# A change to a kernel

A Trainium2 kernel in raw Bass. Each change is traced through the code before it is run; then its result is given, and at the end why.

## The inputs

From the reference program:

~~~python
kernel_name = 'mk_xattn_ffn_d2_seqx_r4_3d6e2e'
~~~

The reference program's inputs, by name, type and shape:

~~~text
x: float32 [16, 256, 256]
ctx_1024: float32 [16, 256, 256]
mask_SxS2_ik1: int32 [256, 256]
L0_xattn_Wq: float32 [16, 256, 16]
L0_xattn_bq: float32 [16, 16]
L0_xattn_Wk: float32 [16, 256, 16]
L0_xattn_bk: float32 [16, 16]
L0_xattn_Wv: float32 [16, 256, 16]
L0_xattn_bv: float32 [16, 16]
L0_xattn_pos_k: float32 [129, 16]
L0_xattn_pos_v: float32 [129, 16]
L0_xattn_W_fc: float32 [256, 256]
L0_xattn_b_fc: float32 [256]
L0_ffn_w_gate: float32 [768, 256]
L0_ffn_w_up: float32 [768, 256]
L0_ffn_w_down: float32 [256, 768]
L1_xattn_Wv: float32 [256, 256]
L1_xattn_Wk: float32 [256, 256]
L1_xattn_Wq: float32 [256, 256]
L1_xattn_Wout: float32 [256, 256]
L1_ffn_gate_w: float32 [8, 256]
L1_ffn_experts_gate_up: float32 [8, 704, 256]
L1_ffn_experts_down: float32 [8, 256, 352]
L1_ffn_shared_gate_w: float32 [704, 256]
L1_ffn_shared_up_w: float32 [704, 256]
L1_ffn_shared_down_w: float32 [256, 704]
L1_ffn_shared_expert_gate_w: float32 [1, 256]
~~~

## The kernel

This version passes the check below. Parts that the changes do not touch are left out, as marked.

~~~python
from contextlib import ExitStack
import concourse.bass as bass
from concourse import mybir
ALU = mybir.AluOpType
ACT = mybir.ActivationFunctionType
F32 = mybir.dt.float32
F16 = mybir.dt.float16
I32 = mybir.dt.int32
X = mybir.AxisListType.X
ABSMAX = bass.bass_isa.ReduceOp.absmax
P = 128
B, S, D = 16, 256, 256
H, DH = 16, 16
K = 64
KT = D // P
NT = B * S // P
SC = 512
NS = B * S // SC
TS = SC // P
# ... lines 20 to 22 left out
IN = 8
GN = S // IN
GC = 4
NC = GN // GC
NB2 = 2 * NC
# ... lines 28 to 35 left out
HI, LO = 0, 1
SPLIT = ((HI, HI), (HI, LO), (LO, HI))
W_UP = 64.0
A_UP = 1024.0
def tokens(ap):
    return ap.rearrange("b s d -> (b s) d").rearrange("(t p) d -> p t d", p=P)
def build(nc, a, out):
    with ExitStack() as ctx:
        def sb(name, shape, dt=F32, stack=ctx):
            return stack.enter_context(nc.sbuf_tensor(name, shape, dt))
        semaphores = {}
        def sem(name):
            if name not in semaphores:
                semaphores[name] = ctx.enter_context(nc.semaphore(name))
            return semaphores[name]
        def dram(name, shape, dt=F32):
            return nc.dram_tensor(name, shape, dt, kind="Internal").ap()
        x_sb = sb("x_sb", [P, NT, D])
        ident = sb("ident", [P, P])
# ... lines 55 to 61 left out
        psum = ctx.enter_context(nc.psum_tensor("psum", [P, 8, 512], F32))
# ... lines 63 to 66 left out
        h_dr = dram("h_dr", [B, H * DH, S])
# ... lines 68 to 73 left out
        def phase_barrier(eng, k):
            eng.drain().then_inc(phase_end, 1)
            eng.wait_ge(phase_end, ENGINES * (k + 1))
            eng.sem_inc(phase_begun, 1)
        apart = {}
        def wait_apart(eng, semaphore, value):
            if eng not in apart:
                apart[eng] = sem(f"apart_{len(apart)}")
            eng.wait_ge(semaphore, value)
            eng.sem_inc(apart[eng], 1)
# ... lines 84 to 102 left out
        def projections(n, wq_ap, wk_ap, wv_ap, bq_ap=None, bk_ap=None, bv_ap=None):
            biased = bq_ap is not None
            xn_ready, ctx_loaded, w_loaded = sem("xn_ready"), sem("ctx_loaded"), sem("w_loaded")
# ... lines 106 to 109 left out
            w_ps, w_sb_done, bq_scaled = sem("w_ps"), sem("w_sb_done"), sem("bq_scaled")
            q_hi, k_hi = sem("q_hi"), sem("k_hi")
            w_hi, xt_hi, ct_hi = sem("w_hi"), sem("xt_hi"), sem("ct_hi")
# ... lines 113 to 180 left out
            def tensor(pe, t):
# ... lines 182 to 189 left out
                pe.wait_ge(w_loaded, 16 * n_w)
                if not biased:
# ... lines 192 to 196 left out
                    ins.then_inc(w_ps, 1)
# ... lines 198 to 228 left out
            def scalar(act, t):
                if biased:
                    act.wait_ge(w_loaded, 16 * n_w)
                    nc.scalar.mul(t["bqk"][:, 0, :], t["bqk"][:, 0, :], SCALE).then_inc(bq_scaled, 1)
                    act.wait_ge(bq_scaled, 1)
                    ins = nc.scalar.mul(t["w"][HI][:, :, :, :], t["w_raw"][:, :, :, :], W_UP)
                else:
                    act.wait_ge(w_ps, 1)
                    ins = nc.scalar.mul(t["w"][HI][:, :, :, :].rearrange("p i k n -> p (i k) n"), psum[:, 0:6, 0:D], W_UP)
                ins.then_inc(w_hi, 1)
                act.sem_inc(k_hi, 1)
                def evacuate(whole, high, which, scale, done):
                    for dst in (whole, high):
                        for hh in range(2):
                            src = psum[:, 4 + hh, :]
# ... lines 244 to 264 left out
            def vector(dve, t):
                dve.wait_ge(w_hi, 1)
                raw = t["w_raw"][:, :, :, :].rearrange("p i k n -> p (i k) n") if biased else psum[:, 0:6, 0:D]
                hi, lo = (w[:, :, :, :].rearrange("p i k n -> p (i k) n") for w in t["w"])
                nc.vector.scalar_tensor_tensor(lo, raw, W_UP, hi, ALU.mult, ALU.subtract).then_inc(w_sb_done, 1)
                if biased:
                    dve.wait_ge(w_loaded, 16 * n_w)
                dve.sem_inc(k_out, 1)
                dve.sem_inc(v_out, 1)
# ... lines 274 to 279 left out
                def low_part(name, b0, high, n, done):
                    dve.wait_ge(high, n)
                    nc.vector.tensor_tensor(t[name][LO][:, :, :], psum[:, b0:b0 + 2, :], t[name][HI][:, :, :],
                                            ALU.subtract).then_inc(done, 1)
# ... lines 284 to 308 left out
        def relative_tables():
# ... lines 310 to 313 left out
            lo = S - 1 - K
            hi = S - 1 + K
# ... lines 316 to 326 left out
            def gpsimd(pool, t):
                nc.gpsimd.memset(t["up"][:, :], W_UP).then_inc(up_set, 1)
                pool.wait_ge(up_set, 1)
                pool.wait_ge(tables_loaded, 16 * (2 * IN + 2))
# ... lines 331 to 346 left out
            def sync(sp, t):
# ... lines 348 to 350 left out
                sp.dma_start(extv_dr[lo:hi + 1, :], pv).then_inc(ext_written, 16)
                sp.dma_start(extv_dr[0:lo, :], pv[0:1, :].broadcast_to((lo, DH))).then_inc(ext_written, 16)
                sp.dma_start(extv_dr[hi + 1:2 * S, :],
                             pv[2 * K:2 * K + 1, :].broadcast_to((2 * S - hi - 1, DH))).then_inc(ext_written, 16)
# ... lines 355 to 370 left out
            def vector(dve, t):
# ... lines 372 to 379 left out
                for part in (HI, LO):
                    ext, src = t["extk"][part], t["pkp"][part]
                    nc.vector.tensor_copy(ext[:, lo:hi + 1], src[:, :])
                    nc.vector.tensor_copy(ext[:, 0:lo], src[:, 0:1].broadcast_to((DH, lo)))
                    ins = nc.vector.tensor_copy(ext[:, hi + 1:2 * S],
# ... lines 385 to 391 stand in the diff
            KR = len(SPLIT) * 2 * DH
            mask_loaded = sem("mask_loaded")
            qd_ready, v_padded, s_ps = sem("qd_ready"), sem("v_padded"), sem("s_ps")
            masked, max_done, exp_done = sem("masked"), sem("max_done"), sem("exp_done")
# ... lines 396 to 402 stand in the diff
                        if not isinstance(it, int) or 0 <= it * NB2 + n - lag < NIT * NB2:
                            f(it, n - lag)
                for n in range(LAG):
                    round_(0, n)
                with eng.Fori(0, NIT - 1, 1) as it:
                    for n in range(LAG, LAG + NB2):
                        round_(it, n)
                for n in range(LAG, LAG + NB2):
# ... lines 411 to 417 stand in the diff
                            for i in range(2)]
                t = {"v": [sb(f"v_b{n_}_{i}", [P, 2, D], stack=stack) for i in range(2)],
                     "vz": parts("v_parts_b", [P, 2, D] if relative else [P, 2, H, 32]),
                     "negmax": sb(f"negmax{n_}", [P, 2, GC], stack=stack),
                     "sums": sb(f"sums{n_}", [P, 2, GC], stack=stack),
# ... lines 423 to 435 stand in the diff
                    t["r"] = [sb(f"rel_heads{n_}_{i}", [P, H, GN], stack=stack) for i in range(2)]
# ... lines 437 to 442 stand in the diff
            def sync(sp, t):
                v_t = v_dr.rearrange("(b t p) d -> p b t d", p=P, t=2)
                h_t = h_dr.rearrange("b (t p) s -> p b t s", p=P)
                r_t = r_dr.rearrange("b (h d) (i g) -> d b h i g", h=H, i=IN)
                if relative:
                    q_t = q0_dr.rearrange("b (t p) s e -> p b t (s e)", p=P)
                    q2_t = q0_dr.rearrange("b (h d) (i g) e -> d b h i (g e)", h=H, i=IN)
# ... lines 450 to 454 left out
                def load(b, bb):
# ... lines 456 to 465 left out
                    else:
                        for k, (pq, pk) in enumerate(SPLIT):
# ... lines 468 to 470 left out
                                sp.dma_start(t["k"][bb][rows, :, :], k_t[pk][:, b, e]).then_inc(done, 16)
                if not relative:
# ... lines 473 to 499 stand in the diff
                    for vz in t["vz"]:
                        for i in (HI, LO):
# ... lines 502 to 506 left out
                pool.sem_inc(v_done, NB2)
                def q_blocks(it, n):
                    bb, c, buf = n // NC % 2, n % NC, n % 2
                    if c == 0:
                        pool.wait_ge(in_loaded[bb], 16 * in_dmas * (it + n // NB2 + 1))
                    pool.wait_ge(s_ps, it * NB2 + n + 1)
                    for i in (HI, LO):
                        for hh in range(2):
                            out_ = t["qd"][buf][i][:, hh * 256:(hh + 1) * 256].rearrange("p (g h i) -> p g h i", g=GC, h=8)
                            src = t["q"][bb][:, hh, :, i].rearrange("p (i g) -> p g i", g=GN)[:, GC * c:GC * (c + 1), :]
# ... lines 517 to 520 left out
                        src = t["q2"][bb][:, :, GC * c:GC * (c + 1), i].rearrange("p h g -> p g h")
# ... lines 522 to 525 left out
                def scale(it, n):
                    pool.wait_ge(recip_done, it * NB2 + n + 1)
# ... lines 528 to 530 left out
                def low_v(it, n):
# ... lines 532 to 534 left out
                    pool.wait_ge(v_hi, it * 2 + n // NC + 1)
# ... lines 536 to 538 left out
                    else:
                        for kt in range(2):
                            for h2 in range(2):
                                (hi, lo) = (z[:, kt, :, :].rearrange("p (j e) c -> p j e c", e=2)
                                            [:, :, h2, h2 * DH:(h2 + 1) * DH] for z in t["vz"][bb])
                                src = t["v"][bb][:, kt, :].rearrange("p (j e d) -> p j e d", e=2, d=DH)[:, :, h2, :]
                                ins = nc.gpsimd.tensor_tensor(lo, src, hi, ALU.subtract)
                    ins.then_inc(v_padded, 1)
# ... lines 547 to 552 stand in the diff
                    bb, c, buf = n // NC % 2, n % NC, n % 2
                    if c == 0:
                        pe.wait_ge(in_loaded[bb], 16 * in_dmas * (it + n // NB2 + 1))
                    if relative:
                        pe.wait_ge(qd_ready, it * NB2 + n + 1)
                    if n >= 2:
                        pe.wait_ge(exp_done if relative else masked, it * NB2 + n - 1)
                    for g in range(GC):
                        s_g = psum[:, buf * 2 + g // 2, (g % 2) * S:(g % 2 + 1) * S]
                        if relative:
                            off = GN - 1 - (GC * c + g)
                            for k, (pq, pk) in enumerate(SPLIT):
                                nc.tensor.matmul(s_g, t["qd2"][buf][pq][:, g * P:(g + 1) * P],
                                                 tables["kw"][pk][:, off:off + S], start=(k == 0), stop=False,
                                                 skip_group_check=True)
# ... lines 568 to 577 left out
                def transposes(it, n):
                    pe.wait_ge(w_ready, it * NB2 + n + 1)
                    for kt in range(2):
                        pe.wait_ge(wt_lo, 2 * (it * NB2 + n) + kt + 1)
                        for g in range(GC):
                            ins = nc.tensor.transpose(psum[:, 4 + kt, g * P:(g + 1) * P],
                                                      t["w"][n % NW][:, g, kt * P:(kt + 1) * P], ident[:, :])
                        ins.then_inc(t_ps, 1)
                def values(it, n):
                    bb, c = n // NC % 2, n % NC
                    if c == 0:
# ... lines 589 to 594 stand in the diff
                            for kt in range(2):
                                for k, (pv, pw) in enumerate(SPLIT):
                                    for j in range(4):
                                        pair = hh * 4 + j
                                        rhs = wt[pw][:, kt, :].rearrange("p (g c) -> p g c", g=GC)[
                                            :, :, pair * 2 * IN:(pair + 1) * 2 * IN]
# ... lines 601 to 611 left out
                    else:
                        for kt in range(2):
                            for k, (pv, pw) in enumerate(SPLIT):
                                for e in range(2):
                                    j = (c // 2 + 2 * e) % 4
                                    ins = nc.tensor.matmul(psum[32 * j:32 * j + 32, 6 + e, 0:S],
                                                           t["vz"][bb][pv][:, kt, NC * e + c, :],
                                                           wt[pw][:, kt, e * S:(e + 1) * S],
                                                           start=(c % 2 == 0 and kt == 0 and k == 0),
# ... lines 621 to 630 stand in the diff
                    bb = n // NC % 2
                    act.wait_ge(in_loaded[bb], 16 * in_dmas * (it + n // NB2 + 1))
                    act.wait_ge(v_done, it * NB2 + NC * (n // NC + 1))
                    if relative:
                        ins = nc.scalar.copy(t["vz"][bb][HI][:, :, :], t["v"][bb][:, :, :])
                    else:
                        for kt in range(2):
                            for h2 in range(2):
                                dst = t["vz"][bb][HI][:, kt, :, :].rearrange("p (j e) c -> p j e c", e=2)
                                src = t["v"][bb][:, kt, :].rearrange("p (j e d) -> p j e d", e=2, d=DH)
                                ins = nc.scalar.copy(dst[:, :, h2, h2 * DH:(h2 + 1) * DH], src[:, :, h2, :])
                    ins.then_inc(v_hi, 1)
                def exps(it, n):
                    act.wait_ge(max_done, it * NB2 + n + 1)
                    for g in range(GC):
                        if relative:
                            src = psum[:, (n % 2) * 2 + g // 2, (g % 2) * S:(g % 2 + 1) * S]
                        else:
                            src = t["ms"][n % 2][:, g // 2, (g % 2) * S:(g % 2 + 1) * S]
# ... lines 650 to 653 left out
                def scale(it, n):
                    act.wait_ge(recip_done, it * NB2 + n + 1)
                    for g in range(GC):
                        w = t["w"][n % NW][:, g, :]
                        ins = nc.scalar.mul(w, w, t["recip"][:, n % 2, g:g + 1])
                    ins.then_inc(w_ready, 1)
                def evacuate(it, n):
                    act.wait_ge(v_done, it * NB2 + NB2 + n - 1)
# ... lines 662 to 668 stand in the diff
                if not relative:
# ... lines 670 to 675 stand in the diff
                    nc.vector.tensor_reduce(t["parity"][:, :], block[:, :].rearrange("p (j e) -> p e j", e=2), X, ALU.add
                                            ).then_inc(parity_set, 1)
                    dve.wait_ge(parity_set, 1)
                    nc.vector.tensor_scalar(t["parity"][:, :], t["parity"][:, :], 1.0 / A_UP, None, ALU.mult
                                            ).then_inc(parity_set, 1)
                    dve.wait_ge(parity_set, 2)
                def maxima(it, n):
                    if relative:
                        dve.wait_ge(s_ps, it * NB2 + n + 3)
                    else:
                        if n >= 2:
                            dve.wait_ge(exp_done, it * NB2 + n - 1)
                        wait_apart(dve, s_ps, it * NB2 + n + 3)
                    src = psum[:, (n % 2) * 2:(n % 2) * 2 + 2, :]
                    if not relative:
                        nc.vector.copy_predicated(t["ms"][n % 2][:, :, :],
                                                  t["mask"][:, :, :].rearrange("p t k -> p (t k)").unsqueeze(1)
                                                  .broadcast_to((P, 2, 2 * S)), src).then_inc(masked, 1)
                        dve.wait_ge(masked, it * NB2 + n + 1)
                        src = t["ms"][n % 2][:, :, :]
# ... lines 696 to 698 left out
                def reciprocals(it, n):
                    dve.wait_ge(exp_done, it * NB2 + n + 1)
                    nc.vector.reciprocal(t["recip"][:, n % 2, :], t["sums"][:, n % 2, :]).then_inc(recip_done, 1)
                def evacuate(it, n):
                    for kt in range(2):
                        dve.wait_ge(wt_hi, 2 * (it * NB2 + n) + kt + 1)
                        nc.vector.scalar_tensor_tensor(t["wt"][n % 2][LO][:, kt, :], psum[:, 4 + kt, :], A_UP,
                                                       t["wt"][n % 2][HI][:, kt, :], ALU.mult, ALU.subtract
                                                       ).then_inc(wt_lo, 1)
# ... lines 708 to 714 stand in the diff
                        even, odd = (psum[:, 6, 0:128].rearrange("p (t g e i) -> p t g e i", t=2, g=GC, e=2)[:, :, :, e, :]
                                     for e in range(2))
                        xv = t["xv"][:, :].rearrange("p (t g i) -> p t g i", t=2, g=GC)
                        nc.vector.tensor_scalar(xv, odd, t["parity"][:, 1:2], None, ALU.mult)
                        nc.vector.scalar_tensor_tensor(
                            t["xm"][:, :].rearrange("p (m i) -> p m i", i=IN),
                            psum[:, 7, :].rearrange("p (m i) -> p m i", i=IN), 1.0 / (A_UP * W_UP),
                            block_rev[:, :].unsqueeze(1).broadcast_to((P, GC * H, IN)), ALU.mult, ALU.mult
                        ).then_inc(x_masked, 1)
                        dve.wait_ge(x_masked, it * NB2 + n + 1)
                        for half in range(2):
                            nc.vector.scalar_tensor_tensor(dst[:, half], even[:, half], t["parity"][:, 0:1], xv[:, half],
                                                           ALU.mult, ALU.add)
                        nc.vector.tensor_reduce(
                            t["r"][bb][:, :, GC * c:GC * (c + 1)].rearrange("p h g -> p g h"),
# ... lines 730 to 740 stand in the diff
            w_loaded, o_ps, x_added = sem("fc_loaded"), sem("o_ps"), sem("x_added")
            w_ps, w_hi, w_done, ones_set = sem("fc_ps"), sem("fc_hi"), sem("fc_done"), sem("ones_set")
            h_sum, h_hi, h_lo = sem("h_sum"), sem("h_hi"), sem("h_lo")
            np_ = len(parts)
            def alloc(stack):
                return {"w": [sb(f"w_fc{n_}_{i}", [P, KT, D], F16, stack=stack) for i in (HI, LO)],
# ... lines 747 to 749 left out
                        "hs": [[sb(f"h_part{n_}_{i}_{part}", [P, 2, SC], F16, stack=stack) for part in (HI, LO)]
                               for i in range(2)]}
            def sync(sp, t):
                sp.dma_start(t["raw"][:, :, :], w_ap.rearrange("(t p) n -> p t n", p=P)).then_inc(w_loaded, 16)
                if bias_ap is not None:
                    sp.dma_start(t["bias"][0:1, :], bias_ap.unsqueeze(0)).then_inc(w_loaded, 16)
                sp.sem_inc(h_lo, 2)
                with sp.Fori(0, NS // 2, 1) as it:
                    for j in range(2):
                        sp.wait_ge(h_lo, it * 2 + j + 1)
                        for i, part in enumerate(parts):
                            src = part.rearrange("b (t p) s -> p t b s", p=P)
                            for hh in range(2):
                                sp.dma_start(t["h"][j][:, i, hh, :].rearrange("p (b s) -> p b s", b=2),
                                             src[:, hh, bass.ds((it * 2 + j) * 2, 2), :]).then_inc(h_loaded[j], 16)
            def gpsimd(pool, t):
                with pool.Fori(0, NS // 2, 1) as it:
                    for j in range(2):
                        h = t["h"][j]
                        if np_ == 2:
                            pool.wait_ge(h_loaded[j], 32 * np_ * (it + 1))
                            nc.gpsimd.tensor_tensor(h[:, 0], h[:, 0], h[:, 1], ALU.add).then_inc(h_sum, 1)
                        pool.wait_ge(h_hi, it * 2 + j + 1)
                        nc.gpsimd.tensor_tensor(t["hs"][j][LO][:, :, :], h[:, 0], t["hs"][j][HI][:, :, :], ALU.subtract
                                                ).then_inc(h_lo, 1)
            def scalar(act, t):
                if transposed:
                    act.wait_ge(w_ps, 1)
                    src = psum[:, 0:2, 0:D]
                else:
                    act.wait_ge(w_loaded, 32 if bias_ap is not None else 16)
                    src = t["raw"][:, :, :]
                nc.scalar.mul(t["w"][HI][:, :, :], src, W_UP).then_inc(w_hi, 1)
                act.sem_inc(o_ps, 2)
                with act.Fori(0, NS // 2, 1) as it:
                    for j in range(2):
# ... lines 786 to 790 left out
                        nc.scalar.copy(t["hs"][j][HI][:, :, :], t["h"][j][:, 0]).then_inc(h_hi, 1)
            def tensor(pe, t):
                if transposed:
                    pe.wait_ge(w_loaded, 16)
# ... lines 795 to 798 left out
                    ins.then_inc(w_ps, 1)
                pe.wait_ge(w_done, 1)
                if bias_ap is not None:
                    pe.wait_ge(w_loaded, 32)
# ... lines 803 to 813 left out
                                    ins = nc.tensor.matmul(o, t["hs"][j][ph][:, kt, m * P:(m + 1) * P],
                                                           t["w"][pw][:, kt, :],
                                                           start=(bias_ap is None and kt == 0 and k == 0),
                                                           stop=(kt == KT - 1 and k == 2))
                        ins.then_inc(o_ps, 1)
            def vector(dve, t):
                dve.wait_ge(w_hi, 1)
                nc.vector.scalar_tensor_tensor(t["w"][LO][:, :, :], psum[:, 0:2, 0:D] if transposed else t["raw"][:, :, :],
                                               W_UP, t["w"][HI][:, :, :], ALU.mult, ALU.subtract).then_inc(w_done, 1)
                if bias_ap is not None:
                    nc.vector.memset(t["ones"][0:1, :], W_UP).then_inc(ones_set, 1)
                dve.sem_inc(x_added, 2)
                with dve.Fori(0, NS // 2, 1) as it:
                    for j in range(2):
                        wait_apart(dve, o_ps, it * 2 + j + 3)
                        for e in range(2):
                            xs = x_sb[:, bass.ds((it * 2 + j) * TS + 2 * e, 2), :]
# ... lines 831 to 834 left out
        def quantised_ffn():
            w_loaded, w_amax, w_step_done, w_recip = sem("w_loaded"), sem("fw_amax"), sem("fw_step"), sem("fw_recip")
            w_round, w_quant, w_ps, w_sb_done = sem("fw_round"), sem("fw_quant"), sem("w_ps"), sem("fw_sb")
# ... lines 838 to 848 left out
            x_hi, w_hi = sem("fx_hi"), sem("w_hi")
            F = 768
            FT = F // P
# ... lines 852 to 878 left out
            def sync(sp, t):
                for i, nm in enumerate(("L0_ffn_w_gate", "L0_ffn_w_up", "L0_ffn_w_down")):
                    w = a[nm]
                    sp.dma_start(t["raw"][:, i, :].rearrange("p (t n) -> p t n", n=w.shape[1]),
                                 w.rearrange("(t p) n -> p t n", p=P)).then_inc(w_loaded, 16)
            def gpsimd(pool, t):
# ... lines 885 to 894 left out
                nc.gpsimd.tensor_tensor(flat, flat, magic, ALU.add).then_inc(w_round, 1)
                pool.wait_ge(w_round, 2)
                nc.gpsimd.tensor_tensor(flat, flat, magic, ALU.subtract).then_inc(w_round, 1)
# ... lines 898 to 913 left out
            def gate_up_weights(t):
                for w, b0 in ((t["wg"], 0), (t["wu"], 3)):
                    for kt in range(KT):
                        src = psum[:, b0:b0 + 3, :].rearrange("p a (f k m) -> p (a f) k m", f=2, k=KT)
                        hi, lo = (w[i][:, kt, :].rearrange("p (f m) -> p f m", f=FT) for i in (HI, LO))
# ... lines 919 to 930 left out
            def tensor(pe, t):
                pe.sem_inc(xt_ps, 1)
# ... lines 933 to 948 left out
                ins.then_inc(w_ps, 1)
# ... lines 950 to 955 left out
                ins.then_inc(w_ps, 1)
# ... lines 957 to 1046 left out
            def vector(dve, t, stats):
# ... lines 1048 to 1093 left out
                for s in range(NS):
# ... lines 1095 to 1104 left out
                    hi, lo = (x[:, :, s * SC:(s + 1) * SC] for x in t["xq"])
# ... lines 1106 to 1126 left out
                with dve.Fori(0, NS // 2, 1) as it:
# ... lines 1128 to 1131 left out
                    def gated(i):
# ... lines 1133 to 1138 left out
                        dst = t["p"][:, 2 * pr:2 * pr + 2, bass.ds(s * SC, SC)]
# ... lines 1140 to 1159 left out
                with dve.Fori(0, NS // 2, 1) as it:
                    def product_up(i):
                        s, pr = it * 2 + i // NP, i % NP
                        dst = t["p"][:, 2 * pr:2 * pr + 2, bass.ds(s * SC, SC)]
# ... lines 1164 to 1185 left out
                def output_parts(j, base, n):
                    dve.wait_ge(d_ps, n + 1)
                    for pr in range(NP):
                        a = t["a"][(j * NP + pr) % 2][:, :].rearrange("p (e n) -> p e n", e=2)
                        hi, lo = (o[:, 2 * pr:2 * pr + 2, :] for o in t["os"][j])
# ... lines 1191 to 1194 left out
                def add(j, n):
                    wait_apart(dve, d_ps, n + 3)
                    for e in range(2):
                        xs = x_sb[:, bass.ds(n * TS + 2 * e, 2), :]
                        o = psum[:, 2 * j + e, :].rearrange("p (m d) -> p m d", m=2)
                        ins = nc.vector.scalar_tensor_tensor(xs, o, col(OUT_STEP), xs, ALU.mult, ALU.add)
                    ins.then_inc(d_added, 1)
# ... lines 1202 to 1208 left out
        def experts():
            NE, NX, FI = 8, 10, 352
            FTS = [(0, 128), (128, 128), (256, 96)]
            raw_loaded = [sem(f"xw_raw{i}") for i in range(2)]
            xw_ps, w_hi, w_lo, r_loaded, r_ps, r_sb = (sem("w_ps"), sem("w_hi"), sem("xw_lo"), sem("xr_loaded"),
# ... lines 1214 to 1217 left out
            h_hi, h_lo = sem("h_hi"), sem("h_lo")
# ... lines 1219 to 1232 left out
                    t["xs"] = sb("xxt_step", [P, KT, SC], stack=inner)
# ... lines 1234 to 1240 left out
                    t["hs"] = [[sb(f"xh_{i}_{part}", [P, 3, SC], F16, stack=inner) for part in (HI, LO)]
                               for i in range(2)]
                return t
            def sources(e):
# ... lines 1245 to 1247 left out
                lo = (e - NE) * FI
# ... lines 1249 to 1268 left out
            def gpsimd(pool, t):
# ... lines 1270 to 1274 left out
                with pool.Fori(0, NS, 1) as s:
                    for m in range(3 * NX):
                        e, f = m // 3, m % 3
                        n = FTS[f][1]
                        hs = t["hs"][e % 2]
                        pool.wait_ge(h_hi, s * 3 * NX + m + 1)
                        nc.gpsimd.tensor_tensor(hs[LO][0:n, f, :], t["h"][m % 3][0:n, :], hs[HI][0:n, f, :],
                                                ALU.subtract).then_inc(h_lo, 1)
# ... lines 1283 to 1286 left out
            def tensor(pe, t):
# ... lines 1288 to 1312 left out
                                ins = nc.tensor.matmul(psum[:, 5, j * 16:j * 16 + NE + 1], t["xs"][:, kt, j * P:(j + 1) * P],
                                                       t["wr"][:, kt, :], start=(kt == 0), stop=(kt == KT - 1))
# ... lines 1315 to 1329 left out
                pe.sem_inc(dn_ps, 2)
# ... lines 1331 to 1358 left out
            def scalar(act, t):
                for e in range(NX):
# ... lines 1361 to 1366 left out
                    nc.scalar.mul(t["wu"][HI][:, e, :, :], psum[:, 2:4, 0:FI], W_UP).then_inc(w_hi, 1)
# ... lines 1368 to 1375 left out
                nc.scalar.activation(t["sg"][:, :], t["lg"][:, :, NE], ACT.Exp, scale=-1.0).then_inc(exp_done, 1)
                def high_part(s, m):
# ... lines 1378 to 1382 left out
                    nc.scalar.copy(t["hs"][e % 2][HI][0:n, f, :], t["h"][m % 3][0:n, :]).then_inc(h_hi, 1)
                with act.Fori(0, NS, 1) as s:
                    for m in range(3 * NX):
# ... lines 1386 to 1388 left out
                        nc.scalar.activation(t["s"][m % 3][0:n, :], psum[0:n, 2 * (m % 3), :], ACT.Silu,
                                             scale=1.0 / W_UP).then_inc(silu_done, 1)
# ... lines 1391 to 1393 left out
            def vector(dve, t):
# ... lines 1395 to 1404 left out
                for e in range(NX):
                    dve.wait_ge(w_hi, e + 1)
# ... lines 1407 to 1460 left out
                dve.sem_inc(h_done, 3)
                dve.sem_inc(x_done, 1)
                with dve.Fori(0, NS, 1) as s:
# ... lines 1464 to 1471 left out
                    def add(e):
                        wait_apart(dve, dn_ps, s * NX + e + 3)
                        for j in range(TS):
                            xs = x_sb[:, s * TS + j, :]
                            ins = nc.vector.scalar_tensor_tensor(xs, psum[:, 6 + j // 2, (j % 2) * D:(j % 2 + 1) * D],
                                                                 t["wts"][:, s * TS + j, e:e + 1], xs, ALU.mult, ALU.add)
                        ins.then_inc(x_done, 1)
# ... lines 1479 to 1501 left out
        with ExitStack() as stack:
            ffn0_t = ffn0[0](stack)
        stats2_v, stats2_s = norm_stats(2)
# ... lines 1505 to 1516 stand in the diff
            moe_t = moe[0](stack)
        kept = {"phase_end", "phase_begun", "out_stored", "x_loaded", "consts_set"}
        def clear(pool):
            for name, used in semaphores.items():
                if name not in kept:
                    pool.sem_clear(used)
        blk = ctx.enter_context(nc.Block())
        @blk.sync
        def _(sp):
            x_t = tokens(a["x"])
            for i in range(4):
                sp.dma_start(x_sb[:, i * 8:(i + 1) * 8, :], x_t[:, i * 8:(i + 1) * 8, :]).then_inc(x_loaded, 16)
# ... lines 1529 to 1537 left out
            phase_barrier(sp, 4)
            phase_barrier(sp, 5)
            proj1[1](sp, proj1_t)
# ... lines 1541 to 1549 stand in the diff
            nc.gpsimd.memset(ident[:, :], 0.0)
            nc.gpsimd.memset(block[:, :], 1.0)
            nc.gpsimd.memset(block_rev[:, :], 1.0)
            nc.gpsimd.memset(eps[:, :], EPS).then_inc(consts_set, 1)
            pool.wait_ge(consts_set, 1)
            nc.gpsimd.affine_select(out=ident[:, :], in_=ident[:, :], compare_op=ALU.not_equal, fill=1.0, base=0,
# ... lines 1556 to 1571 left out
            clear(pool)
            phase_barrier(pool, 3)
            ffn0[2](pool, ffn0_t)
            phase_barrier(pool, 4)
            clear(pool)
            phase_barrier(pool, 5)
# ... lines 1578 to 1587 stand in the diff
            act.wait_ge(consts_set, 3)
            stats0_s(act)
            proj0[3](act, proj0_t)
# ... lines 1591 to 1599 left out
            phase_barrier(act, 5)
            stats2_s(act)
            proj1[3](act, proj1_t)
# ... lines 1603 to 1611 stand in the diff
        def _(dve):
            dve.wait_ge(x_loaded, 64)
            dve.wait_ge(consts_set, 3)
# ... lines 1615 to 1625 left out
            phase_barrier(dve, 5)
            stats2_v(dve)
            proj1[4](dve, proj1_t)
# ... lines 1629 to 1637 stand in the diff
        def _(pe):
            pe.wait_ge(consts_set, 3)
            rel_pe(pe, rel_t)
# ... lines 1641 to 1648 left out
            phase_barrier(pe, 4)
            phase_barrier(pe, 5)
            proj1[2](pe, proj1_t)
# ... lines 1652 to 1660 stand in the diff
        'L0_ffn_w_up', 'L0_ffn_w_down', 'L1_xattn_Wv', 'L1_xattn_Wk', 'L1_xattn_Wq', 'L1_xattn_Wout',
        'L1_ffn_gate_w', 'L1_ffn_experts_gate_up', 'L1_ffn_experts_down', 'L1_ffn_shared_gate_w',
        'L1_ffn_shared_up_w', 'L1_ffn_shared_down_w', 'L1_ffn_shared_expert_gate_w']
# ... lines 1664 to 1678 left out
~~~

## The check

Each version is built for the chip and then run in the instruction-level simulator with its race detector on. The run must end, and the outputs must be finite and agree with the reference within bounds. A version can fail by a data race, a semaphore race, a deadlock, NaN or inf, wrong values, a read of memory that it has not written, or a refusal by the build. The simulator fills memory that was never written with NaN and refuses most reads of bytes that still belong to an earlier tile.

## Change 1, to the kernel above

~~~diff
--- before.py
+++ after.py
@@ -385,7 +385,9 @@
                                                 src[:, 2 * K:2 * K + 1].broadcast_to((DH, 2 * S - hi - 1)))
                 ins.then_inc(ext_filled, 1)
             return alloc, alloc_raw, sync, gpsimd, tensor, vector, regrouped
-        def attention(n_, relative, tables=None, tables_ready=None):
+        def attention(n_, relative, tables=None, tables_ready=None, w_out_ap=None):
+            wo_loaded, wo_ps, wo_hi, wo_done = sem("w_loaded"), sem("w_ps"), sem("w_hi"), sem("w_done")
+            h_hi, fc_ps, fc_added = sem("h_hi"), sem("fc_ps"), sem("fc_added")
             in_loaded = [sem(f"qkv_loaded_{i}") for i in range(2)]
             in_dmas = 4 + IN if relative else 1 + 4 * len(SPLIT)
             NW = 4
@@ -396,7 +398,8 @@
             recip_done, w_ready, t_ps = sem("recip_done"), sem("w_ready"), sem("t_ps")
             wt_hi, wt_lo, v_done = sem("wt_hi"), sem("wt_lo"), sem("v_done")
             v_hi, q_zeroed, parity_set = sem("v_hi"), sem("q_zeroed"), sem("parity_set")
-            NIT, LAG = B // 2, 3
+            NIT = B // 2
+            LAG = 3 if relative else 4
             def rounds(eng, stages):
                 def round_(it, n):
                     for lag, f in stages:
@@ -411,7 +414,7 @@
                     round_(NIT - 1, n)
             x_out, x_masked, zeroed = sem("x_out"), sem("x_masked"), sem("zeroed")
             h_stored = [sem(f"h_stored_{i}") for i in range(2)]
-            out_dmas = 1 + IN if relative else 3
+            out_dmas = 1 + IN
             def alloc(stack):
                 def parts(name, shape):
                     return [[sb(f"{name}{n_}_{i}_{part}", shape, F16, stack=stack) for part in (HI, LO)]
@@ -423,13 +426,14 @@
                      "recip": sb(f"recip{n_}", [P, 2, GC], stack=stack),
                      "w": [sb(f"weights{n_}_{i}", [P, GC, S], stack=stack) for i in range(NW)],
                      "wt": parts("weights_t", [P, 2, 512]),
-                     "h": [sb(f"heads{n_}_{i}", [P, 2, S], stack=stack) for i in range(2)]}
+                     }
                 if relative:
                     t["q"] = [sb(f"q_b{n_}_{i}", [P, 2, S, 2], F16, stack=stack) for i in range(2)]
                     t["k"] = parts("k_b", [P, 2, S])
                     t["q2"] = [sb(f"q_by_i{n_}_{i}", [P, H, GN, 2], F16, stack=stack) for i in range(2)]
                     t["qd"] = parts("q_blocks", [P, 512])
                     t["qd2"] = parts("q_blocks_rel", [P, 512])
+                    t["h"] = [sb(f"heads{n_}_{i}", [P, 2, S], stack=stack) for i in range(2)]
                     t["parity"] = sb(f"parity{n_}", [P, 2], stack=stack)
                     t["xv"] = sb(f"x_odd{n_}", [P, 64], stack=stack)
                     t["xm"] = sb(f"x_masked_t{n_}", [P, 512], stack=stack)
@@ -437,6 +441,9 @@
                 else:
                     t["q"] = [sb(f"q_b{n_}_{i}", [KR, NC, 2, S], F16, stack=stack) for i in range(2)]
                     t["k"] = [sb(f"k_b{n_}_{i}", [KR, NC, S], F16, stack=stack) for i in range(2)]
+                    t["hs"] = [sb(f"head_part{n_}_{i}", [P, 2, S], F16, stack=stack) for i in (HI, LO)]
+                    t["wo"] = [sb(f"w_out{n_}_{i}", [P, KT, D], F16, stack=stack) for i in (HI, LO)]
+                    t["wo_raw"] = sb(f"w_out_raw{n_}", [P, KT, D], stack=stack)
                     t["mask"] = sb(f"mask{n_}", [P, 2, S], I32, stack=stack)
                     t["ms"] = [sb(f"masked_scores{n_}_{i}", [P, 2, 2 * S], stack=stack) for i in range(2)]
                 return t
@@ -473,27 +480,26 @@
                     sp.dma_start(t["mask"][:, :, :], a["mask_SxS2_ik1"].rearrange("(t p) k -> p t k", p=P)
                                  ).then_inc(mask_loaded, 16)
                 if not relative:
+                    w = w_out_ap.rearrange("(t p) n -> p t n", p=P)
+                    for dst, src, n in ((0, 0, P), (P, P + 64, 64), (P + 64, P, 64)):
+                        sp.dma_start(t["wo_raw"][:, :, dst:dst + n], w[:, :, src:src + n]).then_inc(wo_loaded, 16)
                     sp.wait_ge(q_zeroed, 1)
                 for bb in range(2):
                     load(bb, bb)
-                    sp.sem_inc(h_stored[bb], 16)
+                    if relative:
+                        sp.sem_inc(h_stored[bb], 16)
                 with sp.Fori(0, B // 2, 1) as it:
                     for bb in range(2):
                         sp.wait_ge(x_out, it * NB2 + NC * (bb + 1) + 1)
                         if relative:
                             sp.dma_start(h_t[:, it * 2 + bb], t["h"][bb][:, :, :]).then_inc(h_stored[bb], 16)
-                        else:
-                            sp.dma_start(h_t[:, it * 2 + bb, 0], t["h"][bb][:, 0, :]).then_inc(h_stored[bb], 16)
-                            for lo, hi in ((0, 64), (64, 0)):
-                                sp.dma_start(h_t[lo:lo + 64, it * 2 + bb, 1], t["h"][bb][hi:hi + 64, 1, :]
-                                             ).then_inc(h_stored[bb], 16)
-                        if relative:
                             for r in range(IN):
                                 sp.dma_start(r_t[:, it * 2 + bb, :, IN - 1 - r, :],
                                              t["r"][bb][r * DH:(r + 1) * DH, :, :]).then_inc(h_stored[bb], 16)
                         load((it * 2 + bb + 2) % B, bb)
                 for bb in range(2):
-                    sp.wait_ge(h_stored[bb], 16 + 16 * out_dmas * (B // 2))
+                    if relative:
+                        sp.wait_ge(h_stored[bb], 16 + 16 * out_dmas * (B // 2))
                     sp.wait_ge(in_loaded[bb], 16 * in_dmas * (B // 2 + 1))
             def gpsimd(pool, t):
                 if not relative:
@@ -547,6 +553,14 @@
                 rounds(pool, [(0, q_blocks), (2, low_v)] if relative else [(1, scale), (1, low_v)])
             def tensor(pe, t):
                 pe.sem_inc(s_ps, 2)
+                if not relative:
+                    pe.wait_ge(wo_loaded, 48)
+                    for ot in range(2):
+                        for kt in range(KT):
+                            ins = nc.tensor.transpose(psum[:, 6 + kt, ot * P:(ot + 1) * P],
+                                                      t["wo_raw"][:, ot, kt * P:(kt + 1) * P], ident[:, :])
+                    ins.then_inc(wo_ps, 1)
+                    pe.wait_ge(wo_done, 1)
                 if relative:
                     pe.wait_ge(tables_ready, 1)
                 def scores(it, n):
@@ -589,6 +603,8 @@
                         pe.wait_ge(v_padded, it * 2 + n // NC + 1)
                     pe.wait_ge(wt_lo, 2 * (it * NB2 + n) + 4)
                     pe.wait_ge(x_out, it * NB2 + n + 1)
+                    if not relative and c >= 1:
+                        pe.wait_ge(fc_added, it * 2 + n // NC + 1)
                     wt = t["wt"][n % 2]
                     if relative:
                         for hh in range(2):
@@ -621,10 +637,23 @@
                                                            stop=(c % 2 == 1 and kt == 1 and k == 2),
                                                            tile_position=(0, 32 * j), skip_group_check=True)
                     ins.then_inc(v_done, 1)
-                rounds(pe, [(0, scores), (2, transposes), (3, values)])
+                def output(it, n):
+                    if n % NC != NC - 1:
+                        return
+                    pe.wait_ge(x_out, it * NB2 + n + 2)
+                    for m in range(2):
+                        for kt in range(KT):
+                            for k, (ph, pw) in enumerate(SPLIT):
+                                ins = nc.tensor.matmul(psum[:, 6 + m, S:S + D], t["hs"][ph][:, kt, m * P:(m + 1) * P],
+                                                       t["wo"][pw][:, kt, :], start=(kt == 0 and k == 0),
+                                                       stop=(kt == KT - 1 and k == 2), skip_group_check=True)
+                    ins.then_inc(fc_ps, 1)
+                rounds(pe, [(0, scores), (2, transposes), (3, values)] + ([] if relative else [(4, output)]))
             def scalar(act, t):
                 if not relative:
                     act.wait_ge(zeroed, 1)
+                    act.wait_ge(wo_ps, 1)
+                    nc.scalar.mul(t["wo"][HI][:, :, :], psum[:, 6:8, 0:D], W_UP).then_inc(wo_hi, 1)
                 def high_v(it, n):
                     if n % NC != 0:
                         return
@@ -662,7 +691,12 @@
                     for kt in range(2):
                         act.wait_ge(t_ps, 2 * (it * NB2 + n) + kt + 1)
                         nc.scalar.mul(t["wt"][n % 2][HI][:, kt, :], psum[:, 4 + kt, :], A_UP).then_inc(wt_hi, 1)
-                rounds(act, [(0, high_v), (2, evacuate), (0, exps)] + ([(1, scale)] if relative else []))
+                def high_heads(it, n):
+                    if n % NC != NC - 1:
+                        return
+                    act.wait_ge(v_done, it * NB2 + NB2 + n + 1)
+                    nc.scalar.mul(t["hs"][HI][:, :, :], psum[:, 6:8, 0:S], 1.0 / A_UP).then_inc(h_hi, 1)
+                rounds(act, [(0, high_v), (2, evacuate), (0, exps), (1, scale) if relative else (3, high_heads)])
             def vector(dve, t):
                 dve.sem_inc(x_out, 1)
                 dve.sem_inc(wt_lo, 2)
@@ -670,6 +704,10 @@
                     for q in t["q"]:
                         ins = nc.vector.memset(q[:, :, :, :], 0.0)
                     ins.then_inc(q_zeroed, 1)
+                    dve.wait_ge(wo_hi, 1)
+                    nc.vector.scalar_tensor_tensor(t["wo"][LO][:, :, :], psum[:, 6:8, 0:D], W_UP, t["wo"][HI][:, :, :],
+                                                   ALU.mult, ALU.subtract).then_inc(wo_done, 1)
+                    dve.sem_inc(fc_added, 1)
                     dve.wait_ge(mask_loaded, 16)
                     dve.wait_ge(zeroed, 1)
                 else:
@@ -708,7 +746,7 @@
                 def heads(it, n):
                     bb, c = n // NC % 2, n % NC
                     dve.wait_ge(v_done, it * NB2 + NB2 + n + 1)
-                    if c == 0:
+                    if c == 0 and relative:
                         dve.wait_ge(h_stored[bb], (it + n // NB2) * 16 * out_dmas + 16)
                     if relative:
                         dst = t["h"][bb][:, :, :].rearrange("p t (i g) -> p t g i", g=GN)[:, :, GC * c:GC * (c + 1), :]
@@ -730,11 +768,20 @@
                             t["xm"][:, :].rearrange("p (g h i) -> p g h i", g=GC, h=H), X, ALU.add
                         ).then_inc(x_out, 1)
                     elif c == NC - 1:
-                        nc.vector.tensor_scalar(t["h"][bb][:, :, :], psum[:, 6:8, 0:S], 1.0 / A_UP, None,
-                                                ALU.mult).then_inc(x_out, 1)
+                        dve.wait_ge(h_hi, it * 2 + n // NC + 1)
+                        nc.vector.scalar_tensor_tensor(t["hs"][LO][:, :, :], psum[:, 6:8, 0:S], 1.0 / A_UP,
+                                                       t["hs"][HI][:, :, :], ALU.mult, ALU.subtract).then_inc(x_out, 1)
                     else:
                         dve.sem_inc(x_out, 1)
-                rounds(dve, [(0, maxima), (1, reciprocals), (2, evacuate), (3, heads)])
+                def add(it, n):
+                    if n % NC != NC - 1:
+                        return
+                    wait_apart(dve, fc_ps, it * 2 + n // NC + 1)
+                    for m in range(2):
+                        xs = x_sb[:, (it * 2 + n // NC) * 2 + m, :]
+                        ins = nc.vector.scalar_tensor_tensor(xs, psum[:, 6 + m, S:S + D], 1.0 / W_UP, xs, ALU.mult, ALU.add)
+                    ins.then_inc(fc_added, 1)
+                rounds(dve, [(0, maxima), (1, reciprocals), (2, evacuate), (3, heads)] + ([] if relative else [(4, add)]))
             return alloc, sync, gpsimd, tensor, scalar, vector
         def merge_heads(n_, w_ap, transposed, parts, bias_ap=None):
             h_loaded = [sem(f"h_loaded_{i}") for i in range(2)]
@@ -1505,12 +1552,9 @@
         proj1 = projections(1, a["L1_xattn_Wq"], a["L1_xattn_Wk"], a["L1_xattn_Wv"])
         with ExitStack() as stack:
             proj1_t = proj1[0](stack)
-        att1 = attention(1, False)
+        att1 = attention(1, False, w_out_ap=a["L1_xattn_Wout"])
         with ExitStack() as stack:
             att1_t = att1[0](stack)
-        fc1 = merge_heads(1, a["L1_xattn_Wout"], True, (h_dr,))
-        with ExitStack() as stack:
-            fc1_t = fc1[0](stack)
         stats3_v, stats3_s = norm_stats(3)
         moe = experts()
         with ExitStack() as stack:
@@ -1541,9 +1585,7 @@
             phase_barrier(sp, 6)
             att1[1](sp, att1_t)
             phase_barrier(sp, 7)
-            fc1[1](sp, fc1_t)
             phase_barrier(sp, 8)
-            phase_barrier(sp, 9)
             moe[1](sp, moe_t)
         @blk.gpsimd
         def _(pool):
@@ -1578,10 +1620,8 @@
             phase_barrier(pool, 6)
             att1[2](pool, att1_t)
             phase_barrier(pool, 7)
-            fc1[2](pool, fc1_t)
+            clear(pool)
             phase_barrier(pool, 8)
-            clear(pool)
-            phase_barrier(pool, 9)
             moe[2](pool, moe_t)
         @blk.scalar
         def _(act):
@@ -1603,9 +1643,7 @@
             phase_barrier(act, 6)
             att1[4](act, att1_t)
             phase_barrier(act, 7)
-            fc1[4](act, fc1_t)
             phase_barrier(act, 8)
-            phase_barrier(act, 9)
             stats3_s(act)
             moe[4](act, moe_t)
         @blk.vector
@@ -1629,9 +1667,7 @@
             phase_barrier(dve, 6)
             att1[5](dve, att1_t)
             phase_barrier(dve, 7)
-            fc1[5](dve, fc1_t)
             phase_barrier(dve, 8)
-            phase_barrier(dve, 9)
             stats3_v(dve)
             moe[5](dve, moe_t)
         @blk.tensor
@@ -1652,9 +1688,7 @@
             phase_barrier(pe, 6)
             att1[3](pe, att1_t)
             phase_barrier(pe, 7)
-            fc1[3](pe, fc1_t)
             phase_barrier(pe, 8)
-            phase_barrier(pe, 9)
             moe[3](pe, moe_t)
 _INS = ['x', 'ctx_1024', 'mask_SxS2_ik1', 'L0_xattn_Wq', 'L0_xattn_bq', 'L0_xattn_Wk', 'L0_xattn_bk', 'L0_xattn_Wv',
         'L0_xattn_bv', 'L0_xattn_pos_k', 'L0_xattn_pos_v', 'L0_xattn_W_fc', 'L0_xattn_b_fc', 'L0_ffn_w_gate',
~~~

### Trace

1. The hunks in order.
- `attention` gains `w_out_ap` and takes seven semaphores: "w_loaded", "w_ps", "w_hi", "w_done", "h_hi", "fc_ps", "fc_added".
- `LAG` is 4 when not relative, and `out_dmas` is 1 + IN.
- `t["h"]` exists only in the relative case. `t["hs"]`, `t["wo"]` and `t["wo_raw"]` are added for the other.
- sync: three loads of Wout into `wo_raw`. The head stores and the `h_stored` counting go for layer 1.
- tensor: four transposes into banks 6 and 7, a new wait in `values`, and `output` at lag 4 into columns 256:512 of banks 6 and 7.
- scalar: high part of Wout, and `high_heads` at lag 3.
- vector: low part of Wout, low heads, and `add` at lag 4 into `x_sb`.
- Top level: `fc1` is removed, barrier 9 goes, and pool's `clear` moves between barriers 7 and 8.

2. Rounds with `LAG = 4`. NC = 8, NB2 = 16, NIT = 8. The prologue runs n = 0..3, the loop runs n = 4..19 with it = 0..6, and the tail has it = 7. At lag 4 the blocks are 0..15 in each trip, so `n // NC` is 0 or 1. At lag 0 the blocks are 4..19, and the tail cuts at 128. `add` for it = 7, n = 15 indexes x tile (14 + 1) * 2 + 1 = 31, the last of NT = 32. Indices are in range.

3. Barriers. Every engine loses barrier 9 and keeps 7 and 8, so the counts agree. Pool clears after barrier 7 and before barrier 8, and the others do nothing between the two. "h_hi", "w_ps" and "w_hi" are thus zero for `experts`.

4. Are the names taken by `attention` zero when att1 begins? `sem(name)` returns an existing semaphore for a repeated name. `projections` has `w_loaded = sem("w_loaded")`, `w_ps = sem("w_ps")` and `w_hi = sem("w_hi")`, and proj1 runs between barriers 5 and 6, just before att1. Its unbiased path executes `ins.then_inc(w_ps, 1)` on the PE and `ins.then_inc(w_hi, 1)` on ScalarE. Its DMAs raise `w_loaded` to `16 * n_w`.

5. Is there a clear between them? Pool's lines run: 1576 `clear(pool)`, 1577 `phase_barrier(pool, 5)`, 1578 `phase_barrier(pool, 6)`, 1579 `att1[2]`. No clear stands between 5 and 6. Sync is adjacent too: 1539 barrier 5, 1540 `proj1[1]`, 1541 barrier 6. ScalarE, VectorE and PE likewise show only stats2, proj1 and barrier 6. So att1 starts with w_ps at 1, w_hi at 1 and w_loaded at 16 * n_w. The value of `n_w` is in left-out lines; three weights arrive, so 48 is likely.

6. Consequence on ScalarE. `act.wait_ge(wo_ps, 1)` passes with proj1's increment. Only `act.wait_ge(zeroed, 1)` precedes it, and nothing in that orders the PE transposes. `nc.scalar.mul(t["wo"][HI]..., psum[:, 6:8, 0:D], W_UP)` therefore reads banks 6 and 7 unordered with the transposes that write them. The Trainium skill's PSUM page says two engines in one bank and quadrant are not arbitrated, and colliding reads return wrong data.

7. Consequence on VectorE. `dve.wait_ge(wo_hi, 1)` also passes at once, so `scalar_tensor_tensor` reads `wo[HI]` and banks 6 and 7 while ScalarE writes the former and the PE the latter. Nothing orders these either. On the PE, with w_loaded at 48, `pe.wait_ge(wo_loaded, 48)` passes before the three DMAs land, and the transposes read `wo_raw` under a DMA write. Even with another `n_w`, the ScalarE and VectorE races stand. `wo_done` ("w_done") is a name no printed projection line uses, so `pe.wait_ge(wo_done, 1)` waits for VectorE, yet VectorE itself ran early.

8. The steady loop: banks 6 and 7. Round 11 on the PE issues `values(8)` and then `output(7)`. `values(8)` has c = 0 and waits x_out >= 9, met by `heads(7)` (1 + 8). It writes bank 6 quadrant 0 and bank 7 quadrant 2 with start. `output(7)` waits x_out >= 9, then its first matmul has `start=(kt == 0 and k == 0)` over all partitions of bank 6 + m.

9. Does that start hurt the open group? By the Trainium skill's PSUM page, it clears the written-bits of the whole 2 KiB bank in the quadrants it covers, columns 0:256 included. `values(9)`, c = 1, has start False because `c % 2 == 0` fails, and targets the same j = 0 and j = 2. Its first matmul overwrites. The `vz` of head 1 is zero in columns 0..15, so head 0's rows become zero; head 8 in bank 7 is lost too. This recurs for every batch from 1 on. Batch 0 escapes, having no output before it. The new wait on `fc_added` (c >= 1) orders time, not bits. So a second, independent fault gives wrong values.

10. Other orders. `add(7)` lifts fc_added from 1 to 2, and `values(9)` waits 0 + 1 + 1 = 2. `values(8)` needs 2 only at c >= 1, so no cycle appears. `add(7)` reads banks 6 and 7 after fc_ps, which follows `values(8)` in PE completion order, so that read is clean. `high_heads(7)` waits v_done >= 16 + 8, the same bound as `heads`, then h_hi >= 1 gates VectorE, so the two never read the banks together. The next write of `hs[HI]` needs `values(15)`, which follows `fc_added`, hence after `output(7)` read it.

11. Operand forms. `wo` HI is fp16 from fp32 PSUM, and `add` has one PSUM input and one SBUF input. Both are legal. The wo_raw column order matches the old swapped halves of the heads: 64-column blocks of the second tile exchanged.

12. Weighing. Two faults hold on the printed lines. The stale semaphores act at the start of att1, before any values matmul, and leave ScalarE and VectorE accesses with no ordering against PE writes and the Wout DMAs. That is met first and the race detector should report it. The start-flag fault would give wrong values later. A report as a semaphore race or a stale read is possible, but a data race is the forecast.

Verdict before the run: it fails with a data race (chance of passing: 3 in 100).

### Result

The version failed with a data race.

~~~text
PsumBankConflict: PSUM bank conflict (core 0): DVE READ(psum) and the earlier PE WRITE(psum) both use PSUM bank 6, partitions 0-31, and nothing orders them: the earlier instruction is PE instruction #17973 and engine DVE is only synchronized with PE instructions through #17970.
Prior Instruction I-12234 :  PE Matmult out=[dt.float32@psum_set+3200:[[4096, 128], [1, 128]]] in=[dt.float32@ident_set:[[128, 128], [1, 128]], dt.float32@w_out_raw1_set+256:[[512, 128], [1, 128]]] start_tensor_calc=True stop_tensor_calc=True is_transpose=True tile_size=(128, 128) tile_position=(0, 0) 
Current Instruction I-5692 : DVE TensorScalarPtr wait:S[w_hi]>=1 out=[dt.float16@w_out1_1_set:[[512, 128], [1, 512]]] in=[dt.float32@psum_set+3072:[[4096, 128], [512, 2], [1, 256]], 64, dt.float16@w_out1_0_set:[[512, 128], [1, 512]]] op0=AluOpType.mult reverse0=False op1=AluOpType.subtract reverse1=False apply_transpose=False is_tensor_scalar_addr=False is_scalar_tensor_tensor=True is_tensor_tensor_scan=False negate_second_output=False  update:S[w_done]++1
~~~

## Trying a fix

Steps 4 to 7 found it: `S[w_hi]>=1` in the DVE message counts proj1's stale increment, so bank 6 is read beside PE #17973. Names idle until the removed `fc1` are needed. Step 9's start clear is mended too: `output` and `add` must precede the next `values`.

~~~diff
--- before.py
+++ after.py
@@ -387,6 +387,6 @@
             return alloc, alloc_raw, sync, gpsimd, tensor, vector, regrouped
         def attention(n_, relative, tables=None, tables_ready=None, w_out_ap=None):
-            wo_loaded, wo_ps, wo_hi, wo_done = sem("w_loaded"), sem("w_ps"), sem("w_hi"), sem("w_done")
-            h_hi, fc_ps, fc_added = sem("h_hi"), sem("fc_ps"), sem("fc_added")
+            wo_loaded, wo_ps, wo_hi, wo_done = sem("fc_loaded"), sem("fc_ps"), sem("fc_hi"), sem("fc_done")
+            h_hi, fc_ps, fc_added = sem("h_hi"), sem("o_ps"), sem("fc_added")
             in_loaded = [sem(f"qkv_loaded_{i}") for i in range(2)]
             in_dmas = 4 + IN if relative else 1 + 4 * len(SPLIT)
@@ -604,5 +604,5 @@
                     pe.wait_ge(wt_lo, 2 * (it * NB2 + n) + 4)
                     pe.wait_ge(x_out, it * NB2 + n + 1)
-                    if not relative and c >= 1:
+                    if not relative:
                         pe.wait_ge(fc_added, it * 2 + n // NC + 1)
                     wt = t["wt"][n % 2]
@@ -649,5 +649,5 @@
                                                        stop=(kt == KT - 1 and k == 2), skip_group_check=True)
                     ins.then_inc(fc_ps, 1)
-                rounds(pe, [(0, scores), (2, transposes), (3, values)] + ([] if relative else [(4, output)]))
+                rounds(pe, [(0, scores), (2, transposes)] + ([] if relative else [(4, output)]) + [(3, values)])
             def scalar(act, t):
                 if not relative:
@@ -782,5 +782,5 @@
                         ins = nc.vector.scalar_tensor_tensor(xs, psum[:, 6 + m, S:S + D], 1.0 / W_UP, xs, ALU.mult, ALU.add)
                     ins.then_inc(fc_added, 1)
-                rounds(dve, [(0, maxima), (1, reciprocals), (2, evacuate), (3, heads)] + ([] if relative else [(4, add)]))
+                rounds(dve, [(0, maxima), (1, reciprocals), (2, evacuate)] + ([] if relative else [(4, add)]) + [(3, heads)])
             return alloc, sync, gpsimd, tensor, scalar, vector
         def merge_heads(n_, w_ap, transposed, parts, bias_ap=None):
~~~

The borrowed names served `fc1` from zero after proj1 and att1, so their waits should now count only Wout's events. In round 11 `output(7)` needs x_out 9 from `heads(7)`, `add(7)` raises fc_added to 2, and only then does `values(8)` start its group, so no clear falls inside one. Both lists had to be reordered, since `add` after `heads(8)` would deadlock. Left-out lines remain the main risk. Chance of passing: 85 in 100.

The patched version passed the check.

The pass confirms that the patched waits and the new order satisfy the check; the patched version was not run on a chip. The names and the reordering were tested only together, so neither is proven alone. The patch cures both faults and keeps the fused output. It gives up an overlap: `values` with c = 0 now also waits for `add` of the previous batch. No other printed place needs mending.

## Why change 1 failed

The deciding rule comes from the code: a wait orders only what its counted increments follow, and `sem(name)` returns a standing semaphore with its count. Before the change, `merge_heads` did this work under names that proj1's printed lines do not raise.

For the start flag, the Trainium skill's PSUM page gives the rule: a start clears the bits of the whole bank in every quadrant written, so a group open there loses its partial sum. Before the change, no other matmul shared those banks during `values`.

A chip would be harmed. The same page says a collision between engines is not arbitrated and colliding reads return mostly wrong data. Apart from that, the low part of Wout could be computed from unfinished inputs.

The trace in hindsight. The forecast of a data race was right, by the right cause. Steps 4 to 7 decided it, and the message confirms the VectorE half of step 7.

The 48 for `w_loaded` in steps 5 and 7, and so the DMA race on `wo_raw`, rests on left-out lines, and the result does not settle it.

Steps 8 and 9 recount correctly. No run shows that fault alone, since the first run stopped at the race and the one try mended both. The patched version does not have it: `output(7)` follows `values(7)`, when the even and odd pair is complete, and `values(8)` opens its group only after `add(7)`.

To carry over. When a change makes a phase take semaphores by name from a shared table, look up every name in the phases since the last clear, and compare each first wait with the count already standing. When a start matmul is added to a bank that holds an accumulation group, check that the group in those quadrants is complete at that point in the issue order.
